# A change to a kernel

A Trainium2 kernel in raw Bass. Each change is traced through the code before it is run; then its result is given, and at the end why.

## The inputs

From the reference program:

~~~python
kernel_name = 'mk_flamingo_gated_d1_seqx_r8_20ba4e'
~~~

The reference program's inputs, by name, type and shape:

~~~text
x: float32 [1, 1024, 128]
ctx_768: float32 [1, 6404, 96]
g_xattn: float32 [1]
g_ffn: float32 [1]
L0_xattn_Wq: float32 [128, 128]
L0_xattn_bq: float32 [128]
L0_xattn_Wk: float32 [96, 128]
L0_xattn_bk: float32 [128]
L0_xattn_Wv: float32 [96, 128]
L0_xattn_bv: float32 [128]
L0_ffn_W1: float32 [8, 128, 512]
L0_ffn_b1: float32 [8, 512]
L0_ffn_W2: float32 [8, 512, 128]
L0_ffn_b2: float32 [8, 128]
L0_ffn_Wr: float32 [128, 8]
L0_ffn_br: float32 [8]
~~~

## The kernel

This version passes the check below. Parts that the changes do not touch are left out, as marked.

~~~python
import itertools
from contextlib import ExitStack
import concourse.bass as bass
from concourse import mybir
F32 = mybir.dt.float32
F32R = mybir.dt.float32r
I32 = mybir.dt.int32
U32 = mybir.dt.uint32
ALU = mybir.AluOpType
ACT = mybir.ActivationFunctionType
AX = mybir.AxisListType
P = 128
BANK = 512
BLOCK_TILES = [2, 3, 3]
NB = len(BLOCK_TILES)
FIRST_TILE = [sum(BLOCK_TILES[:b]) for b in range(NB)]
NATURAL_GROUP = 8
WINDOW = 4
LAG = 2
P_RING = 3
H_LAG = 3
H_RING = 4
# ... lines 23 to 29 stand in the diff
POST_PLACED = dict(limits=1, u_copy=2, project=3, gate=3, residual=3, stats=3, scale=4, turn=6, logits=7, shift=7, compare=8, exp=8,
                   equal=9, rank=9, choose=9, weights=10, count=11, offsets=11, slots=12, tiles=13, pick=14, share=16, gains=20)
POST_LAST = dict(u_copy=1, project=2, gate=2, residual=2, stats=4, lean=5, normalize=6, normalize_last=7, turn=8, split=9, logits=9,
# ... lines 33 to 44 left out
TURNED_BY_VECTOR = 9
# ... lines 46 to 50 left out
def attention_experts(nc, x, ctx, g_xattn, g_ffn, wq, bq, wk, bk, wv, bv, w1, b1, w2, b2, wr, br, out):
    _, NTOK, D = x.shape
    _, NKEY, C = ctx.shape
    HID = wq.shape[1]
    E, _, H = w1.shape
    NT = NTOK // P
    FULL = NKEY // P
    TAIL = NKEY - FULL * P
    NC = FULL + 1
    CA = C + 1
    NG = -(-NC // NATURAL_GROUP)
    NW = -(-NC // WINDOW)
    UNITS = -(-NC // 2)
    HC = H // P
    FU = E * HC
# ... lines 66 to 70 left out
    SPAN = SPAN_TILES * P
    SCALE = float(HID) ** -0.5
    MAXN = max(BLOCK_TILES) * P
    assert D == P and HID == P and H == HC * P and sum(BLOCK_TILES) == NT and TAIL > 0 and C == 96 and SPAN <= BANK
    assert NB == 3 and E * P <= 3 * SPAN
    xv = x.rearrange("a (p t) d -> p (a t) d", t=NT)
    outv = out.rearrange("a (p t) d -> p (a t) d", t=NT)
# ... lines 78 to 85 left out
    assert NMAX == NW and WINDOW * P == BANK and NB == 3
    STAGE_KEY = 2 * STAGE_UNITS * P
    ROUND_BLOCK = [0, 0, 1, 2]
# ... lines 89 to 93 left out
    assert STAGE_KEY % PASS[0] == 0 and ROUND_AT[1] + PLACES[1] < NMAX
    SLOTS = [(r, t, key, min(PASS[r], ROUND_KEYS[r][1] - key), ROUND_AT[r] + w)
             for r in range(ROUNDS) for w, key in enumerate(range(*ROUND_KEYS[r], PASS[r])) for t in range(BLOCK_TILES[ROUND_BLOCK[r]])]
# ... lines 97 to 103 stand in the diff
    def slots_at(b, i):
        if b == 0:
            at = SLOTS_UNTIL[0] + sum(FIRST_BLOCK_PASSES[0:i])
            return range(at, at + FIRST_BLOCK_PASSES[i])
        if b + 1 == NB or i > MAX_UNIT:
            return []
        n, places = SLOTS_UNTIL[3] - SLOTS_UNTIL[2], MAX_UNIT + 1
        return range(SLOTS_UNTIL[2] + i * n // places, SLOTS_UNTIL[2] + (i + 1) * n // places)
# ... lines 112 to 116 left out
    with ExitStack() as stack:
        def sb(name, shape, dt=F32):
            return stack.enter_context(nc.sbuf_tensor(name, shape, dt))
        def sem(name):
            return stack.enter_context(nc.semaphore(name))
# ... lines 122 to 141 left out
        assert W_SLOTS - W_RING == E // 2
# ... lines 143 to 150 left out
        NROW = E * HC + E
        rows = sb("rows", [NROW, P])
        cols = sb("cols", [P, NROW])
# ... lines 154 to 157 left out
        tanh_g = sb("tanh_g", [P, 2])
        minus_half = sb("minus_half", [P, NT])
        earlier = sb("earlier", [P, E, E])
        tok = sb("tok", [P, NT, D])
        norm = sb("norm", [P, NT, D])
        stats = sb("stats", [P, 2, NT, 6])
# ... lines 164 to 177 left out
        rsum = sb("rsum", [P, NT])
        gsum = sb("gsum", [P, NT])
        xT_hi = sb("xT_hi", [P, SPAN], F32R)
        xT_lo = sb("xT_lo", [P, SPAN], F32R)
        lg = sb("lg", [P, NT, E])
        lmax = sb("lmax", [P, NT])
        ld = sb("ld", [P, NT, E])
        le = sb("le", [P, NT, E])
        cmp_gt = sb("cmp_gt", [P, 3, E, E])
        cmp_eq = sb("cmp_eq", [P, 3, E, E])
        rank = sb("rank", [P, NT, E])
        esum = sb("esum", [P, NT])
        einv = sb("einv", [P, NT])
        picked = sb("picked", [P, NT, E])
        psumw = sb("psumw", [P, NT])
        pinv = sb("pinv", [P, NT])
        routed = sb("routed", [P, NT, E])
# ... lines 195 to 197 left out
        y_r = shared[:, SPAN:3 * SPAN].rearrange("p (k n) -> p k n", k=2)
# ... lines 199 to 206 left out
        assert 5 * SPAN + (X_SPARE + 2 * Y_RING) * P <= 6 * BANK
# ... lines 208 to 210 left out
        result = norm
        ctxT_f = [w_raw[:, r, k, :] for r in range(W_RING) for k in range(2)] + [shared[:, k * BANK:(k + 1) * BANK] for k in range(6)]
        assert H == BANK and SPAN <= BANK
# ... lines 214 to 221 left out
        both = sb("both", [P, PLACED, E])
# ... lines 223 to 233 left out
        expert_of = sb("expert_of", [1, LOADS])
        column_of = sb("column_of", [1, 2, LOADS], I32)
        picked_place = sb("picked_place", [P, TOP, PLACED, E])
# ... lines 237 to 242 stand in the diff
        ps = stack.enter_context(nc.psum_tensor("ps", [P, 8, BANK], F32))
        UNIT_BANKS = [ps[:, 0:2, :], ps[:, 2:4, :]]
        MPAIR = ps[:, 4:6, :]
        UB = [ps[:, 6, :], ps[:, 7, :]]
        UPAIR = ps[:, 6:8, :]
        small_in, x_in, w_consts_in = sem("small_in"), sem("x_in"), sem("w_consts_in")
        x_later_in = sem("x_later_in")
        ctx_in = [sem(f"ctx_in{g}") for g in range(NG)]
        w_in = [sem(f"w_in{r}") for r in range(W_SLOTS)]
        out_done = sem("out_done")
        ident_ready, pad_zeroed, ones_ready, earlier_ready, pool_step = sem("ident_ready"), sem("pad_zeroed"), sem("ones_ready"), sem("earlier_ready"), sem("pool_step")
        column_ready = sem("column_ready")
        small_turned, small_copied, tanh_ready = sem("small_turned"), sem("small_copied"), sem("tanh_ready")
        rows_turned, rows_copied, psum_ones = sem("rows_turned"), sem("rows_copied"), sem("psum_ones")
        fold_made, fold_copied = sem("fold_made"), sem("fold_copied")
        var_ready, rstd_ready, norm_ready, first_norm = sem("var_ready"), sem("rstd_ready"), sem("norm_ready"), sem("first_norm")
        x_turned, x_copied = sem("x_turned"), sem("x_copied")
        qk_made, q_lo_ready = sem("qk_made"), sem("q_lo_ready")
        ctx_turned, ctxT_hi_ready, ctxT_f_ready, ctxT_lo_ready = sem("ctx_turned"), sem("ctxT_hi_ready"), sem("ctxT_f_ready"), sem("ctxT_lo_ready")
        ctxT_lo_split, first_projected, first_copied, q_second_ready, drop_ready = sem("ctxT_lo_split"), sem("first_projected"), sem("first_copied"), sem("q_second_ready"), sem("drop_ready")
        ctx_hi_ready, ctx_lo_ready = sem("ctx_hi_ready"), sem("ctx_lo_ready")
        q_hi_ready = sem("q_hi_ready")
        max_scores, max_reduced, nmax_ready, max_row, row_ready = sem("max_scores"), sem("max_reduced"), sem("nmax_ready"), sem("max_row"), sem("row_ready")
        scores_ready, ex_ready, lo_ready, ex_used = sem("scores_ready"), sem("ex_ready"), sem("lo_ready"), sem("ex_used")
        pool_lo_ready = sem("pool_lo_ready")
        u_copied, projected, logits_ready, soft_in, exp_ready = sem("u_copied"), sem("projected"), sem("logits_ready"), sem("soft_in"), sem("exp_ready")
        xT_lo_ready, routed_ready, r_turned, r_copied = sem("xT_lo_ready"), sem("routed_ready"), sem("r_turned"), sem("r_copied")
        w1_hi_ready, w2_hi_ready, w_lo_ready = sem("w1_hi_ready"), sem("w2_hi_ready"), sem("w_lo_ready")
        below_ready, tables_ready, slots_zeroed, zeroes_in = sem("below_ready"), sem("tables_ready"), sem("slots_zeroed"), sem("zeroes_in")
        chosen_ready, rows_counted, columns_ready, slots_ready, gain_ready = sem("chosen_ready"), sem("rows_counted"), sem("columns_ready"), sem("slots_ready"), sem("gain_ready")
        rows_placed, bias_1_in, bias_2_in = sem("rows_placed"), sem("bias_1_in"), sem("bias_2_in")
        xs_in = [sem(f"xs_in{r}") for r in range(X_RING)]
        xs_turned, xs_hi_ready, xs_lo_ready = sem("xs_turned"), sem("xs_hi_ready"), sem("xs_lo_ready")
        hs_made, hs_summed, hs_turned, hs_hi_ready, hs_lo_ready = sem("hs_made"), sem("hs_summed"), sem("hs_turned"), sem("hs_hi_ready"), sem("hs_lo_ready")
        ys_made, ys_copied, ys_summed = sem("ys_made"), sem("ys_copied"), sem("ys_summed")
        ys_stored = [sem(f"ys_stored{r}") for r in range(Y_RING)]
        lean_ready, w1_lo_split, w2_lo_split = sem("lean_ready"), sem("w1_lo_split"), sem("w2_lo_split")
        rows_fetched, first_summed, placed_ready = sem("rows_fetched"), sem("first_summed"), sem("placed_ready")
        h_made, h_ready, h_lo_ready, h_used = sem("h_made"), sem("h_ready"), sem("h_lo_ready"), sem("h_used")
# ... lines 282 to 287 stand in the diff
        def tiles(b):
# ... lines 289 to 297 stand in the diff
        assert NW == TURNED_BY_VECTOR + 4
        def row_bank(r):
            return UB[1] if r == 1 else MPAIR[:, 0, :]
        def unit_scores(u, js):
            b = u // UNITS
            n = width(b)
            if b == 0:
                return ps[:, u % 2, 0:len(js) * n].rearrange("p (k n) -> p k n", n=n)
            return UNIT_BANKS[(u + 1) % 2][:, 0:len(js), 0:n]
        def max_home(s):
            if s < SLOTS_UNTIL[0]:
                return flat(UPAIR if s % 2 else MPAIR)
            if s < SLOTS_UNTIL[2]:
                return flat(MPAIR if s % 2 else UNIT_BANKS[1])
            return MPAIR[:, s % 2, :]
        assert UNITS % 2 == 0 and SLOTS_UNTIL[0] % 2 == 0 and 2 * width(0) == BANK
# ... lines 314 to 316 left out
                engine.wait_ge(pool_lo_ready, u - POOL_LO.start + 1)
            else:
                engine.wait_ge(lo_ready, u + 1 - (len(POOL_LO) if u >= UNITS else 0))
# ... lines 320 to 331 stand in the diff
            return slice(END_PARTS[part][0] * P, (END_PARTS[part][-1] + 1) * P)
        def step_at(b, i, name):
            return POST[b].get(name) == i
        def bank_of_hidden(u):
            return ps[:, [3, 2, 1, 0][u % 4], :]
        def hs_bank(j):
            return ps[:, 2 + j % 2, :]
        def hsT_bank(j):
            return ps[:, j % 2, :]
        def ys_bank(j):
            return ps[:, 4 + j % 2, 0:2 * P]
        XS_BANK = UB[1][:, 0:P]
        NB1 = BLOCK_TILES[PLACED_LAST]
        CHOICE = ps[:, 4, :]
# ... lines 346 to 355 left out
        assert bounds[9] <= BANK
        def y_bank(e):
            return ps[:, 4 + (e + SLOT_TILES) % 2, :]
# ... lines 359 to 363 left out
        assert H_RING == 4 and SPAN <= H and 2 * H + 3 * SPAN <= P_RING * 2 * MAXN
# ... lines 365 to 367 left out
        assert NB * UNITS % 2 == 0
        block = stack.enter_context(nc.Block())
        @block.sync
        def _(sync):
# ... lines 372 to 374 left out
            for g in range(NG):
# ... lines 376 to 378 left out
                if g == 0:
                    later = slice(BLOCK_TILES[0], NT)
                    sync.dma_start(tok[:, later, :], xv[:, later, :]).then_inc(x_later_in, 16)
# ... lines 382 to 389 left out
            sync.dma_start(rows[0:E * HC, :], b1.rearrange("e (c p) -> (e c) p", p=P)).then_inc(w_consts_in, 16)
            sync.dma_start(rows[E * HC:NROW, :], b2).then_inc(w_consts_in, 16)
            sync.wait_ge(ctxT_lo_ready, TURNED_BY_VECTOR)
# ... lines 393 to 417 left out
            def fetch_routing(e):
                if e == 0:
                    sync.wait_ge(r_stored, 16)
                if e >= 2:
                    sync.wait_ge(y_scaled, e - 1)
# ... lines 423 to 443 left out
            sync.dma_start(outv[:, 0:PLACED, :], result[:, 0:PLACED, :]).then_inc(out_done, 16)
            sync.wait_ge(result_ready, 1)
            sync.dma_start(outv[:, last_tiles(0), :], result[:, last_tiles(0), :]).then_inc(out_done, 16)
            sync.wait_ge(out_done, 16 * (1 + len(END_PARTS)))
        @block.gpsimd
        def _(pool):
            steps = [0]
            def step(ins):
                steps[0] += 1
                ins.then_inc(pool_step, 1)
                pool.wait_ge(pool_step, steps[0])
# ... lines 455 to 459 left out
            def inverse_deviation(k):
                which, b = k // NB, k % NB
                pool.wait_ge(var_ready, k + 1)
                nc.gpsimd.tensor_tensor(rstd[:, which, tiles(b)], veps[:, which, tiles(b)],
                                        minus_half[:, tiles(b)], ALU.pow).then_inc(rstd_ready, 1)
            def normalize(k):
                which, b = k // NB, k % NB
                pool.wait_ge(rstd_ready, k + 1)
                for t in range(FIRST_TILE[b], FIRST_TILE[b] + BLOCK_TILES[b]):
                    last = nc.gpsimd.tensor_scalar(norm[:, t, :], tok[:, t, :], mv[:, which, t, 0:1],
                                                   rstd[:, which, t:t + 1], ALU.subtract, ALU.mult)
                last.then_inc(norm_ready, 1)
            inverse_deviation(0)
            pool.wait_ge(first_norm, 1)
            last = TURNED_BY_VECTOR * BANK
            step(nc.gpsimd.memset(ctxT_hi[C:CA, last:NKEY].bitcast(F32), 1.0))
            step(nc.gpsimd.memset(ctxT_hi[C:CA, NKEY:NC * P].bitcast(F32), 0.0))
            nc.gpsimd.memset(ch[:, 0:FULL, C].bitcast(F32), 1.0)
# ... lines 478 to 485 stand in the diff
                keys = slice(js[0] * P, js[0] * P + n)
                pool.wait_ge(ctxT_f_ready, w + 1)
                nc.gpsimd.tensor_tensor(ctxT_lo[0:C, keys], ctxT_f[w % len(ctxT_f)][0:C, 0:n],
# ... lines 489 to 495 left out
                nc.gpsimd.tensor_tensor(cl[:, js[0]:js[-1] + 1, :], raw[:, js[0]:js[-1] + 1, :],
                                        hi.bitcast(F32), ALU.subtract).then_inc(ctx_lo_ready, 1)
            for w in range(0, 4):
# ... lines 499 to 513 stand in the diff
                pool.wait_ge(ex_ready, u + 1)
                pool.wait_ge(ex_used, u - P_RING + 1)
                nc.gpsimd.tensor_tensor(ex_pair(ex_lo, u % P_RING, js, n), ex_whole(u, js, n),
# ... lines 517 to 541 left out
            pool.wait_ge(ctxT_lo_ready, TURNED_BY_VECTOR)
            nc.gpsimd.memset(x_spare[:, 0, :], 0.0).then_inc(slots_zeroed, 1)
            inverse_deviation(NB)
            normalize(NB)
            inverse_deviation(NB + 1)
# ... lines 547 to 582 left out
            inverse_deviation(2 * NB - 1)
# ... lines 584 to 592 left out
            def add_output(e):
                pool.wait_ge(y_scaled, e + 1)
                if e > 1:
                    pool.wait_ge(y_added, e - 1)
                nc.gpsimd.tensor_tensor(acc, acc, y_r[:, e % 2, :], ALU.add).then_inc(y_added, 1)
# ... lines 598 to 600 left out
        def _(act):
# ... lines 602 to 605 left out
            nc.scalar.copy(wkqT[:, :], UB[1][:, 0:CA + P]).then_inc(small_copied, 1)
            act.wait_ge(fold_made, 1)
            nc.scalar.activation(mq_sb[:, :], UB[1][:, CA + P:2 * CA + P], ACT.Copy, scale=SCALE)
            nc.scalar.activation(bias_col[:, :], UB[1][0:CA, 2 * CA + P:2 * CA + P + 1], ACT.Copy,
                                 scale=SCALE).then_inc(fold_copied, 1)
            def copy_ctxT_hi(w):
                js = window_chunks(w)
                n = len(js) * P
                rows_ = CA if w < TURNED_BY_VECTOR else C
# ... lines 615 to 619 left out
            def copy_ctxT_whole(w):
                n = len(window_chunks(w)) * P
                nc.scalar.copy(ctxT_f[w][0:C, 0:n], window_bank(w)[0:C, 0:n]).then_inc(ctxT_f_ready, 1)
            def copy_x(b):
                act.wait_ge(x_turned, b + 1)
                nc.scalar.copy(xT[:, span(b)], x_home(b)[:, 0:width(b)]).then_inc(x_copied, 1)
            def copy_qk(b):
# ... lines 627 to 629 left out
                nc.scalar.activation(q_hi[:, span(b)], UB[1][0:CA, 0:width(b)], ACT.Identity,
                                     bias=bias_col[:, :]).then_inc(q_hi_ready, 1)
            copy_x(0)
# ... lines 633 to 637 left out
            for w in range(2, TURNED_BY_VECTOR - 1, 2):
                copy_ctxT_hi(w)
                copy_ctxT_hi(w + 1)
                copy_ctxT_whole(w)
# ... lines 642 to 648 stand in the diff
                for b, unit in TURN_X_UNIT.items():
                    if i == unit:
                        copy_x(b)
                for b, unit in QK_UNIT.items():
                    if i == unit:
# ... lines 654 to 656 left out
                if i == ROWS_UNIT:
                    act.wait_ge(rows_turned, 1)
                    nc.scalar.copy(cols[:, :], UB[1][:, 0:NROW]).then_inc(rows_copied, 1)
                    nc.scalar.activation(tanh_g[:, :], gates[:, :], ACT.Tanh).then_inc(tanh_ready, 1)
            def post(b, i):
                n = width(b)
                if step_at(b, i, "u_copy"):
                    act.wait_ge(ex_used, (b + 1) * UNITS)
                    n_u = n if b else 2 * n
                    nc.scalar.copy(u_sb[:, 0:n_u], UB[b % 2][0:CA, 0:n_u]).then_inc(u_copied, 1)
                if step_at(b, i, "first_copy"):
                    act.wait_ge(first_projected, 1)
                    nc.scalar.activation(first_share, UB[0][:, N0 * (HID + 1):N0 * (HID + 2)], ACT.Exp)
                    nc.scalar.copy(first_proj, UB[0][:, 0:N0 * (HID + 1)].rearrange("p (t h) -> p t h", h=HID + 1)).then_inc(first_copied, 1)
                if step_at(b, i, "normalize"):
                    act.wait_ge(lean_ready, 1)
                    for t in range(FIRST_TILE[b], NT - 1):
                        nc.scalar.activation(norm[:, t, :], tok[:, t, :], ACT.Identity, bias=lean[:, t:t + 1],
                                             scale=rstd[:, 1, t:t + 1])
                if step_at(b, i, "normalize_last"):
                    nc.scalar.activation(norm[:, NT - 1, :], tok[:, NT - 1, :], ACT.Identity, bias=lean[:, NT - 1:NT],
                                         scale=rstd[:, 1, NT - 1:NT]).then_inc(norm_ready, 1)
                if step_at(b, i, "turn"):
                    act.wait_ge(x_turned, NB + b + 1)
                    if b == NB - 1:
                        nc.scalar.copy(xT_hi[:, :], UB[b % 2][:, 0:n])
                    nc.scalar.copy(xT[:, span(b)], UB[b % 2][:, 0:n]).then_inc(x_copied, 1)
# ... lines 684 to 686 left out
                if step_at(b, i, "copy_r"):
                    act.wait_ge(r_turned, 1)
                    nc.scalar.copy(rT[:, :], UB[b % 2][0:E, 0:n]).then_inc(r_copied, 1)
                    act.wait_ge(r_copied, 1)
                    act.dma_start(r_dram[:, :], rT[:, :]).then_inc(r_stored, 16)
            def round_first(e):
                act.wait_ge(scores_ready, (NB - 1) * UNITS + ((e + 1) * HC - 1) // 2 + 1)
# ... lines 694 to 703 left out
            for b in range(NB):
                n = width(b)
                for i in range(UNITS):
# ... lines 707 to 714 left out
                    if u == POOL_LO.start:
                        act.wait_ge(ctxT_lo_ready, TURNED_BY_VECTOR)
# ... lines 717 to 722 left out
                    if b == NB - 1:
# ... lines 724 to 728 left out
                        for j, unit in enumerate(FIRST_SLOTS):
                            if i == unit:
# ... lines 731 to 743 left out
            def rectify(u):
                act.wait_ge(h_made, u + 1)
                if u >= H_RING:
                    act.wait_ge(h_used, u - H_RING + 1)
# ... lines 748 to 750 left out
                src = bank_of_hidden(u)[:, 0:SPAN]
                nc.scalar.activation(hid(ex_hi, u), src, ACT.Relu, bias=cols[:, u:u + 1])
                nc.scalar.activation(src, src, ACT.Relu, bias=cols[:, u:u + 1]).then_inc(h_ready, 1)
# ... lines 754 to 762 left out
            rectify(0)
            copy_slots(SLOT_TILES - 2)
            rectify(1)
# ... lines 766 to 771 stand in the diff
        def _(dve):
            steps = [0]
            def step(ins):
                steps[0] += 1
                ins.then_inc(dve_step, 1)
                dve.wait_ge(dve_step, steps[0])
            def statistics(which, b):
                for t in range(BLOCK_TILES[b]):
                    last = nc.vector.bn_stats(stats[:, which, FIRST_TILE[b] + t, :], tok[:, FIRST_TILE[b] + t, :])
                step(last)
                for t in range(BLOCK_TILES[b]):
                    last = nc.vector.bn_aggr(mv[:, which, FIRST_TILE[b] + t, :], stats[:, which, FIRST_TILE[b] + t, :])
                step(last)
                nc.vector.tensor_scalar(veps[:, which, tiles(b)], mv[:, which, tiles(b), 1], EPS, None,
                                        ALU.add).then_inc(var_ready, 1)
            def split_q(b):
                dve.wait_ge(q_hi_ready, b + 1)
                nc.vector.scalar_tensor_tensor(out=q_lo[:, span(b)], in0=UB[1][0:C, 0:width(b)],
                                               scalar=bias_col[0:C, :],
                                               in1=q_hi[0:C, span(b)].bitcast(F32), op0=ALU.add,
                                               op1=ALU.subtract).then_inc(q_lo_ready, 1)
# ... lines 793 to 797 left out
            def finish_max(r):
                ts = tiles(ROUND_BLOCK[r])
                dve.wait_ge(max_reduced, SLOTS_UNTIL[r])
                nc.vector.tensor_reduce(nmax[:, ts], pmax[:, ts, ROUND_AT[r]:ROUND_AT[r] + PLACES[r] + (1 if r == 1 else 0)], AX.X, ALU.max,
# ... lines 802 to 818 left out
            statistics(0, 0)
            dve.wait_ge(rstd_ready, 1)
            for t in range(BLOCK_TILES[0]):
# ... lines 822 to 830 stand in the diff
            finish_max(0)
            row_max(0)
            for w in range(TURNED_BY_VECTOR, NW - 1):
                split_window(w)
            def post(b, i):
                n, ts = width(b), tiles(b)
                nt = BLOCK_TILES[b]
                bank = UB[b % 2]
                proj = bank[:, 0:nt * (HID + 1)].rearrange("p (t h) -> p t h", h=HID + 1)
                if step_at(b, i, "gate"):
                    dve.wait_ge(projected, b + 1)
                    if b == 0:
                        for t in range(nt):
                            last = nc.vector.scalar_tensor_tensor(out=proj[:, t, :], in0=first_proj[:, t, :], scalar=first_share[:, t:t + 1],
                                                                  in1=proj[:, t, :], op0=ALU.mult, op1=ALU.add)
                        step(last)
                    step(nc.vector.reciprocal(rsum[:, ts], proj[:, :, HID]))
                    dve.wait_ge(tanh_ready, 1)
                    step(nc.vector.tensor_scalar(gsum[:, ts], rsum[:, ts], tanh_g[:, 0:1], None, ALU.mult))
                if step_at(b, i, "residual"):
                    for t in range(nt):
                        ft = FIRST_TILE[b] + t
                        last = nc.vector.scalar_tensor_tensor(out=tok[:, ft, :], in0=proj[:, t, 0:HID],
                                                              scalar=gsum[:, ft:ft + 1], in1=tok[:, ft, :],
                                                              op0=ALU.mult, op1=ALU.add)
                    step(last)
                if step_at(b, i, "stats"):
                    statistics(1, b)
                if step_at(b, i, "scale"):
                    dve.wait_ge(rstd_ready, NB + b + 1)
                    for t in range(nt):
                        ft = FIRST_TILE[b] + t
                        last = nc.vector.tensor_scalar(norm[:, ft, :], tok[:, ft, :], mv[:, 1, ft, 0:1], rstd[:, 1, ft:ft + 1],
                                                       ALU.subtract, ALU.mult)
                    last.then_inc(norm_ready, 1)
                if step_at(b, i, "lean"):
                    dve.wait_ge(rstd_ready, NB + b + 1)
                    nc.vector.scalar_tensor_tensor(out=lean[:, ts], in0=mv[:, 1, ts, 0], scalar=-1.0, in1=rstd[:, 1, ts],
                                                   op0=ALU.mult, op1=ALU.mult).then_inc(lean_ready, 1)
                if step_at(b, i, "split"):
                    dve.wait_ge(x_copied, NB + b + 1)
                    nc.vector.tensor_tensor(xT_lo[:, :], xT[:, span(b)], xT_hi[:, :].bitcast(F32),
                                            ALU.subtract).then_inc(xT_lo_ready, 1)
                if step_at(b, i, "shift"):
# ... lines 875 to 877 left out
                    bias = br_sb[:, :].unsqueeze(1).to_broadcast([P, nt, E])
                    from_ = lg[:, ts, :]
                    if b == PLACED_LAST:
                        from_ = lg_p
                        nc.vector.tensor_tensor(lg_p, logits, bias, ALU.add)
                    step(nc.vector.tensor_tensor(lg[:, ts, :], logits, bias, ALU.add))
                    step(nc.vector.tensor_reduce(lmax[:, ts], from_, AX.X, ALU.max))
                    nc.vector.tensor_tensor(ld[:, ts, :], from_,
                                            lmax[:, ts].unsqueeze(2).to_broadcast([P, nt, E]),
                                            ALU.subtract).then_inc(soft_in, 1)
                if step_at(b, i, "compare"):
                    own = lg[:, ts, :].unsqueeze(3).to_broadcast([P, nt, E, E])
                    other = (lg_p if b == PLACED_LAST else lg[:, ts, :]).unsqueeze(2).to_broadcast([P, nt, E, E])
# ... lines 891 to 915 left out
                if step_at(b, i, "share"):
                    nc.vector.tensor_tensor(routed[:, ts, :], picked[:, ts, :],
                                            pinv[:, ts].unsqueeze(2).to_broadcast([P, nt, E]),
                                            ALU.mult).then_inc(routed_ready, 1)
                if step_at(b, i, "choose"):
# ... lines 921 to 923 left out
                    nc.vector.tensor_scalar(both[:, ts, :], placed, float(TOP), None, ALU.is_lt).then_inc(chosen_ready, 1)
# ... lines 925 to 936 left out
                if step_at(b, i, "slots"):
# ... lines 938 to 942 left out
                    step(nc.vector.scalar_tensor_tensor(out=place, in0=first_of[:, :].unsqueeze(1).to_broadcast([P, PLACED, E]),
                                                        scalar=float(P), in1=place, op0=ALU.mult, op1=ALU.add))
                    step(nc.vector.tensor_tensor(picked_place[:, :, :, :], chosen[:, :, :, :],
                                                 place.unsqueeze(1).to_broadcast([P, TOP, PLACED, E]), ALU.mult))
                    step(nc.vector.tensor_reduce(slot_f, picked_place[:, :, :, :], AX.X, ALU.add))
                    nc.vector.tensor_copy(slot[:, :, :], slot_f).then_inc(slots_ready, 1)
                if step_at(b, i, "tiles"):
# ... lines 950 to 953 left out
                    nc.vector.tensor_scalar(column_of[:, 0, :], expert_of[:, :], E - 1.0, float(H), ALU.min, ALU.mult)
                    nc.vector.tensor_scalar(column_of[:, 1, :], expert_of[:, :], E - 1.0, float(P), ALU.min,
                                            ALU.mult).then_inc(columns_ready, 1)
                if step_at(b, i, "gains"):
                    dve.wait_ge(routed_ready, b + 1)
                    step(nc.vector.tensor_tensor(gain_of[:, :, :, :], chosen[:, :, :, :],
                                                 routed[:, 0:PLACED, :].unsqueeze(1).to_broadcast([P, TOP, PLACED, E]), ALU.mult))
                    step(nc.vector.tensor_reduce(gain[:, :, :], gain_of[:, :, :, :], AX.X, ALU.add))
                    nc.vector.tensor_scalar(gain[:, :, :], gain[:, :, :], tanh_g[:, 1:2], None, ALU.mult).then_inc(gain_ready, 1)
# ... lines 963 to 975 left out
            for b in range(NB):
                n = width(b)
                for i in range(UNITS):
# ... lines 979 to 999 left out
                    for e in range(E):
                        if b == NB - 1 and i == SPLIT_1.get(e):
                            split_first(e)
                        if b == NB - 1 and i == SPLIT_2.get(e):
# ... lines 1004 to 1009 stand in the diff
                        finish_max(b + 2)
                    for later, unit in SPLIT_UNIT.items():
                        if b == 0 and i == unit:
                            split_q(later)
                    if b:
                        post(b - 1, i)
                    if b == NB - 1:
                        for j, unit in enumerate(FIRST_SLOTS):
                            if i == unit:
# ... lines 1019 to 1048 left out
            def scale_output(e, part=None):
                cut = slice(0, SPAN) if part is None else end_columns(part)
                if not part:
                    dve.wait_ge(h_used, (e + 1) * HC)
                    dve.wait_ge(r_b_in[e % 2], 16 * (e // 2 + 1))
                    if e == 0:
                        dve.wait_ge(ys_summed, SLOT_TILES)
                    if e > 2:
                        dve.wait_ge(y_added, e - 2)
                dst = y_r[:, e % 2, cut] if e else acc
                nc.vector.scalar_tensor_tensor(out=dst, in0=y_bank(e)[:, cut],
                                               scalar=cols[:, E * HC + e:E * HC + e + 1],
                                               in1=r_b[:, e % 2, cut], op0=ALU.add, op1=ALU.mult).then_inc(y_scaled, 1)
            def gather_sum(k, t):
# ... lines 1063 to 1066 left out
                if k:
                    dve.wait_ge(first_summed, t + 1)
                summed = nc.vector.scalar_tensor_tensor(out=result[:, t, :], in0=fetched[:, t, k, :], scalar=gain[:, k, t:t + 1],
# ... lines 1070 to 1075 stand in the diff
                    scale_output(e - 1)
                dve.wait_ge(h_ready, u + 1)
                if u >= H_RING:
                    dve.wait_ge(h_used, u - H_RING + 1)
                nc.vector.tensor_tensor(hid(ex_lo, u), bank_of_hidden(u)[:, 0:SPAN], hid(ex_hi, u).bitcast(F32),
                                        ALU.subtract).then_inc(h_lo_ready, 1)
                if u % HC == H_LAG and e > 0 and u < FU - 1:
                    scale_output(e - 1)
                if GATHER_UNIT <= u < GATHER_UNIT + TOP * PLACED:
                    gather_sum(*divmod(u - GATHER_UNIT, PLACED))
            for piece, base in enumerate((tok, result)):
                dve.wait_ge(sum_turned, piece + 1)
# ... lines 1088 to 1100 stand in the diff
            pe.wait_ge(ident_ready, 1)
            def keep_warm(n, bank):
                for _ in range(n):
                    nc.tensor.transpose(bank[:, 0:P], ident[:, :], ident[:, :])
            keep_warm(WARM_UP, MPAIR[:, 0, :])
            pe.wait_ge(small_in, 4 * 16)
            nc.tensor.transpose(UB[1][:, 0:CA], wk_sb[:, :], ident[0:CA, 0:CA])
            nc.tensor.transpose(UB[1][:, CA:CA + P], wq_sb[:, :], ident[:, :]).then_inc(small_turned, 1)
            keep_warm(WARM_FOLD, MPAIR[:, 0, :])
# ... lines 1110 to 1116 stand in the diff
                if 4 <= w < TURNED_BY_VECTOR:
                    pe.wait_ge(ctxT_f_ready, w - 3)
                elif w >= TURNED_BY_VECTOR + 2:
                    pe.wait_ge(max_reduced, SLOTS_UNTIL[0] - (NW - 1 - w))
                elif w >= TURNED_BY_VECTOR:
                    pe.wait_ge(ctxT_f_ready, w - 2)
                for k, j in enumerate(js):
                    last = nc.tensor.transpose(window_bank(w)[0:C, k * P:(k + 1) * P], raw[:, j, :], ident[:, :])
                last.then_inc(ctx_turned, 1)
            def turn_x(which, b, bank):
                if which == 0 and b == 0:
                    pe.wait_ge(first_norm, 1)
                else:
                    pe.wait_ge(norm_ready, which * NB + b)
                for t in range(BLOCK_TILES[b]):
                    last = nc.tensor.transpose(bank[:, t * P:(t + 1) * P], norm[:, FIRST_TILE[b] + t, :], ident[:, :])
                last.then_inc(x_turned, 1)
            def make_qk(b):
                dst = UB[1][0:CA, 0:width(b)]
                pe.wait_ge(fold_copied, 1)
                pe.wait_ge(x_copied, b + 1)
                nc.tensor.matmul(dst, mq_sb[:, :], xT[:, span(b)], start=True, stop=True).then_inc(qk_made, 1)
            def score_for_max(s):
# ... lines 1140 to 1144 left out
                elif s == 1:
                    pe.wait_ge(q_lo_ready, 1)
                if r in (1, 3) and s <= SLOTS_UNTIL[r - 1] + 1:
                    pe.wait_ge(row_ready, r)
                if SLOTS_UNTIL[0] <= s <= SLOTS_UNTIL[0] + 1:
                    pe.wait_ge(ctxT_lo_split, s - SLOTS_UNTIL[0] + 2)
                pe.wait_ge(ctxT_hi_ready, (key + w - 1) // BANK + 1)
                if key + w > TURNED_BY_VECTOR * BANK:
# ... lines 1153 to 1158 left out
                last.then_inc(max_scores, 1)
            def turn_max(r):
                b = ROUND_BLOCK[r]
# ... lines 1162 to 1168 stand in the diff
                                            start=True, stop=True)
                last.then_inc(max_row, 1)
            turn_x(0, 0, x_home(0))
# ... lines 1172 to 1189 stand in the diff
                turn_window(w)
            def beside_first_block(i):
# ... lines 1192 to 1197 stand in the diff
                        make_qk(b)
                if i == SECOND_ROW_UNIT:
                    turn_max(1)
                if i == ROWS_UNIT:
                    pe.wait_ge(w_consts_in, 8 * 16)
                    pe.wait_ge(row_ready, 2)
                    nc.tensor.transpose(UB[1][:, 0:NROW], rows[:, :], ident[0:NROW, 0:NROW]).then_inc(rows_turned, 1)
            def scores(b, i):
                u = b * UNITS + i
                n = width(b)
                if i == 0 or u == STAGE_UNITS:
                    pe.wait_ge(row_ready, round_of(b, i) + 1)
                    pe.wait_ge(q_lo_ready, b + 1)
                if b == 0:
                    window = unit_chunks(i)[-1] // WINDOW
                    if window < TURNED_BY_VECTOR:
                        pe.wait_ge(ctxT_lo_ready, window + 1)
                    else:
                        pe.wait_ge(ctxT_lo_split, window + 1 - TURNED_BY_VECTOR)
# ... lines 1217 to 1223 stand in the diff
                    else:
                        wait_lo(pe, u - 2)
                for k, j in enumerate(unit_chunks(i)):
# ... lines 1227 to 1232 left out
            def values(b, i):
# ... lines 1234 to 1237 left out
                dst = UB[b % 2][:, n:2 * n] if stage else UB[b % 2][:, 0:n]
                first, final = {0: (0, 2 * STAGE_UNITS - 1), 1: (2 * STAGE_UNITS, NC - 1)}.get(round_of(b, i), (0, NC - 1))
                wait_lo(pe, u)
                if u == 0:
                    pe.wait_ge(ctxT_lo_split, NW - TURNED_BY_VECTOR)
# ... lines 1243 to 1248 left out
                if i == 0 and b == 1:
                    pe.wait_ge(rows_copied, 1)
# ... lines 1251 to 1257 left out
            def post(b, i):
                n, nt = width(b), BLOCK_TILES[b]
                bank = UB[b % 2]
# ... lines 1261 to 1279 left out
                if step_at(b, i, "turn"):
                    turn_x(1, b, bank)
                if step_at(b, i, "logits"):
                    pe.wait_ge(x_copied, NB + b + 1)
# ... lines 1284 to 1397 left out
            def expert_out(u):
                e, c = divmod(u, HC)
                pe.wait_ge(h_lo_ready, u + 1)
                if c == 0:
                    if e < 2:
                        pe.wait_ge(ys_copied, SLOT_TILES - 1 + e)
                    else:
                        pe.wait_ge(y_scaled, e - 1)
                dst = y_bank(e)[:, 0:SPAN]
# ... lines 1407 to 1409 left out
                nc.tensor.matmul(dst, w2_lo[:, e, c, :], hi, start=False, stop=(c == HC - 1)).then_inc(h_used, 1)
            def turn_sum(experts, bank):
                pe.wait_ge(y_added, experts - 1)
# ... lines 1413 to 1415 left out
            def turn_expert(e, tiles_, bank, done):
                for t in tiles_:
                    at = (t - tiles_[0]) * P
                    last = nc.tensor.transpose(bank[:, at:at + P], y_r[:, e % 2, t * P:(t + 1) * P], ident[:, :])
# ... lines 1420 to 1430 left out
            for v in range(3, FU + H_LAG):
                if v < FU:
                    hidden(v)
                if v == FU - 1:
                    turn_sum(E - 2, UB[1])
                if v == FU + H_LAG - 1:
                    pe.wait_ge(y_scaled, E - 1)
# ... lines 1438 to 1444 stand in the diff
        'L0_ffn_br']
_OUTS = [((1, 1024, 128), 'float32')]
def kernel(**inputs):
# ... lines 1448 to 1464 left out
~~~

## The check

Each version is built for the chip and then run in the instruction-level simulator with its race detector on. The run must end, and the outputs must be finite and agree with the reference within bounds. A version can fail by a data race, a semaphore race, a deadlock, NaN or inf, wrong values, a read of memory that it has not written, or a refusal by the build. The simulator fills memory that was never written with NaN and refuses most reads of bytes that still belong to an earlier tile.

## Change 1, to the kernel above

~~~diff
--- before.py
+++ after.py
@@ -23,7 +23,6 @@
 W_RING = 2
 WARM_UP = 10
 WARM_FOLD = 4
-WARM_NORM = 6
 EPS = 1e-5
 POST_FIRST = dict(u_copy=3, project=5, first_copy=6, project_second=7, gate=7, residual=8, stats=9, turn=13, logits=14, shift=15, compare=16, exp=17,
                   equal=18, rank=18, choose=19, weights=20, pick=21, share=23)
@@ -97,7 +96,7 @@
     SLOTS_UNTIL = [sum(PLACES[k] * BLOCK_TILES[ROUND_BLOCK[k]] for k in range(r + 1)) for r in range(ROUNDS)]
     MAX_UNIT = UNITS - 3
     ROW_UNIT = UNITS - 1
-    FIRST_BLOCK_PASSES = [0, 1, 1, 0, 1, 1, 1, 1, 1, 1, 1, 0, 1, 1, 1, 2, 2, 2, 2, 2, 2, 2, 2, 1, 0, 0]
+    FIRST_BLOCK_PASSES = [0, 1, 1, 0, 1, 1, 1, 1, 1, 1, 0, 0, 1, 1, 2, 2, 2, 2, 2, 2, 2, 2, 2, 1, 0, 0]
     assert len(FIRST_BLOCK_PASSES) == UNITS
     assert sum(FIRST_BLOCK_PASSES) == SLOTS_UNTIL[2] - SLOTS_UNTIL[0]
     assert sum(FIRST_BLOCK_PASSES[0:SECOND_ROW_UNIT - 1]) >= SLOTS_UNTIL[1] - SLOTS_UNTIL[0]
@@ -237,6 +236,7 @@
         slot = sb("slot", [P, TOP, PLACED], U32)
         gain_of = sb("gain_of", [P, TOP, PLACED, E])
         gain = sb("gain", [P, TOP, PLACED])
+        last_gain = sb("last_gain", [P, 1])
         r_dram = nc.dram_tensor("routing", [E, SPAN], F32).ap()
         x_slots = nc.dram_tensor("x_slots", [SLOT_TILES * P, D], F32).ap()
         y_slots = nc.dram_tensor("y_slots", [SLOT_TILES * P, D], F32).ap()
@@ -282,6 +282,7 @@
         r_stored, y_scaled, y_added = sem("r_stored"), sem("y_scaled"), sem("y_added")
         r_b_in = [sem("r_b_in0"), sem("r_b_in1")]
         sum_turned, y_turned, result_ready = sem("sum_turned"), sem("y_turned"), sem("result_ready")
+        last_copied = sem("last_copied")
         dve_step = sem("dve_step")
         def width(b):
             return BLOCK_TILES[b] * P
@@ -289,9 +290,10 @@
             return slice(FIRST_TILE[b], FIRST_TILE[b] + BLOCK_TILES[b])
         def span(b):
             return slice(FIRST_TILE[b] * P, (FIRST_TILE[b] + BLOCK_TILES[b]) * P)
-        QK_UNIT = {1: 1, 2: 8}
-        TURN_X_UNIT = {2: 6}
-        SPLIT_UNIT = {1: 2, 2: 9}
+        QK_UNIT = {1: 8, 2: 17}
+        TURN_X_UNIT = {1: 6, 2: 15}
+        STATISTICS_UNIT = {1: 3, 2: 10}
+        SPLIT_UNIT = {1: 9, 2: 18}
         ROWS_UNIT = SECOND_ROW_UNIT + 2
         def window_bank(w):
             return ps[:, [2, 3, 5, 6][w - TURNED_BY_VECTOR] if w >= TURNED_BY_VECTOR else w % 4, :]
@@ -320,12 +322,13 @@
         def ex_whole(u, js, n):
             return shared[:, E * P + (u % P_RING) * 2 * P * BLOCK_TILES[0]:][:, 0:len(js) * n].rearrange("p (k n) -> p k n", n=n)
         def x_home(b):
-            return [UB[0], ps[:, TURNED_BY_VECTOR % 4, :], UB[1]][b]
+            return UB[1] if b else UB[0]
         def flat(pair):
             return pair.rearrange("p k n -> p (k n)")
         assert max(POST_FIRST.values()) < UNITS and max(POST_PLACED.values()) < UNITS and max(POST_LAST.values()) < SLOT_TILES
         LAST_TILES = slice(FIRST_TILE[-1], NT)
         END_PARTS = [range(0, SPAN_TILES - 1), range(SPAN_TILES - 1, SPAN_TILES)]
+        assert len(END_PARTS) == 2
         def last_tiles(part):
             return slice(FIRST_TILE[-1] + END_PARTS[part][0], FIRST_TILE[-1] + END_PARTS[part][-1] + 1)
         def end_columns(part):
@@ -478,8 +481,6 @@
             step(nc.gpsimd.memset(ch[:, FULL, C:CA].bitcast(F32), 0.0))
             nc.gpsimd.memset(ch[0:TAIL, FULL, C:CA].bitcast(F32), 1.0).then_inc(ones_ready, 1)
             pool.wait_ge(ones_ready, 1)
-            inverse_deviation(1)
-            normalize(1)
             def split_ctxT(w):
                 js = window_chunks(w)
                 n = len(js) * P
@@ -499,15 +500,17 @@
                 split_ctxT(w)
             for g in range(0, 2):
                 split_ctx(g)
-            inverse_deviation(2)
-            normalize(2)
             for w in range(4, 7):
                 split_ctxT(w)
+            inverse_deviation(1)
+            normalize(1)
             split_ctx(2)
             for w in range(7, TURNED_BY_VECTOR):
                 split_ctxT(w)
             for g in range(3, NG):
                 split_ctx(g)
+            inverse_deviation(2)
+            normalize(2)
             for u in POOL_LO:
                 js = unit_chunks(u)
                 n = width(0)
@@ -642,7 +645,6 @@
                 copy_ctxT_whole(w + 1)
             copy_ctxT_hi(TURNED_BY_VECTOR - 1)
             copy_ctxT_whole(TURNED_BY_VECTOR - 1)
-            copy_x(1)
             for w in range(TURNED_BY_VECTOR, NW):
                 copy_ctxT_hi(w)
             def beside_first_block(i):
@@ -766,6 +768,10 @@
             copy_slots(SLOT_TILES - 1)
             for u in range(2, FU):
                 rectify(u)
+            act.wait_ge(h_used, FU)
+            act.wait_ge(y_added, E - 3)
+            nc.scalar.activation(y_r[:, (E - 1) % 2, end_columns(1)], y_bank(E - 1)[:, end_columns(1)], ACT.Identity,
+                                 bias=cols[:, E * HC + E - 1:E * HC + E]).then_inc(last_copied, 1)
             act.wait_ge(result_ready, len(END_PARTS))
             act.dma_start(outv[:, last_tiles(1), :], result[:, last_tiles(1), :]).then_inc(out_done, 16)
         @block.vector
@@ -822,9 +828,6 @@
                 last = nc.vector.tensor_scalar(norm[:, t, :], tok[:, t, :], mv[:, 0, t, 0:1], rstd[:, 0, t:t + 1],
                                                ALU.subtract, ALU.mult)
             last.then_inc(first_norm, 1)
-            dve.wait_ge(x_later_in, 16)
-            statistics(0, 1)
-            statistics(0, 2)
             split_q(0)
             for s in range(SLOTS_UNTIL[0]):
                 reduce_max(s)
@@ -1004,6 +1007,10 @@
                             split_second(e)
                     if b == 0 and i == 0:
                         split_window(NW - 1)
+                    for later, unit in STATISTICS_UNIT.items():
+                        if b == 0 and i == unit:
+                            dve.wait_ge(x_later_in, 16)
+                            statistics(0, later)
                     if b == 0 and i == SECOND_ROW_UNIT - 2:
                         finish_max(1)
                     if b + 1 < NB and i == MAX_UNIT:
@@ -1070,6 +1077,7 @@
                                                         in1=result[:, t, :] if k else tok[:, t, :],
                                                         op0=ALU.mult, op1=ALU.add)
                 summed.then_inc(placed_ready if k else first_summed, 1)
+            step(nc.vector.tensor_scalar(last_gain[:, :], routed[:, NT - 1, E - 1:E], tanh_g[:, 1:2], None, ALU.mult))
             for u in range(FU):
                 e = u // HC
                 if u == FU - 1:
@@ -1088,13 +1096,12 @@
                 src = UB[1 - piece][:, 0:SPAN].rearrange("p (t d) -> p t d", d=P)
                 step(nc.vector.scalar_tensor_tensor(out=result[:, LAST_TILES, :], in0=src, scalar=tanh_g[:, 1:2],
                                                     in1=base[:, LAST_TILES, :], op0=ALU.mult, op1=ALU.add))
-            for part in range(len(END_PARTS)):
-                scale_output(E - 1, part)
+            scale_output(E - 1, 0)
             for part, turned in enumerate(END_PARTS):
                 dve.wait_ge(y_turned, part + 1)
                 src = ps[:, part, 0:len(turned) * P].rearrange("p (t d) -> p t d", d=P)
                 ts = last_tiles(part)
-                nc.vector.scalar_tensor_tensor(out=result[:, ts, :], in0=src, scalar=tanh_g[:, 1:2],
+                nc.vector.scalar_tensor_tensor(out=result[:, ts, :], in0=src, scalar=last_gain[:, :] if part else tanh_g[:, 1:2],
                                                in1=result[:, ts, :], op0=ALU.mult, op1=ALU.add).then_inc(result_ready, 1)
         @block.tensor
         def _(pe):
@@ -1110,7 +1117,6 @@
             pe.wait_ge(small_copied, 1)
             nc.tensor.matmul(UB[1][:, CA + P:2 * CA + P], wqT, wkT, start=True, stop=True)
             nc.tensor.matmul(UB[1][0:CA, 2 * CA + P:2 * CA + P + 1], wkT, bq_sb[:, :], start=True, stop=True).then_inc(fold_made, 1)
-            keep_warm(WARM_NORM, MPAIR[:, 0, :])
             def turn_window(w):
                 js = window_chunks(w)
                 pe.wait_ge(ctx_in[js[0] // NATURAL_GROUP], 16 if js[-1] < FULL else 32)
@@ -1162,7 +1168,7 @@
                 pe.wait_ge(nmax_ready, r + 1)
                 pe.wait_ge(max_reduced, SLOTS_UNTIL[r])
                 if r == 1:
-                    pe.wait_ge(q_lo_ready, NB)
+                    pe.wait_ge(q_lo_ready, 2)
                 for t in range(BLOCK_TILES[b]):
                     ft = FIRST_TILE[b] + t
                     last = nc.tensor.matmul(row_bank(r)[C:CA, t * P:(t + 1) * P], nmax[:, ft:ft + 1], ident[:, :],
@@ -1172,18 +1178,10 @@
             turn_window(0)
             turn_window(1)
             make_qk(0)
-            for w in range(2, 4):
-                turn_window(w)
             for s in range(SLOTS_UNTIL[0]):
                 score_for_max(s)
-                w = 4 + s
-                if s % 2 and w < TURNED_BY_VECTOR:
-                    turn_window(w - 1)
-                    turn_window(w)
-            turn_window(TURNED_BY_VECTOR - 1)
-            pe.wait_ge(ctxT_f_ready, TURNED_BY_VECTOR - 3)
-            turn_x(0, 1, x_home(1))
-            for w in range(TURNED_BY_VECTOR, NW - 2):
+                turn_window(s + 2)
+            for w in range(SLOTS_UNTIL[0] + 2, NW - 2):
                 turn_window(w)
             turn_max(0)
             for w in range(NW - 2, NW):
@@ -1192,6 +1190,8 @@
                 for b, unit in TURN_X_UNIT.items():
                     if i == unit:
                         pe.wait_ge(q_lo_ready, b)
+                        if unit > ROWS_UNIT:
+                            pe.wait_ge(rows_copied, 1)
                         turn_x(0, b, x_home(b))
                 for b, unit in QK_UNIT.items():
                     if i == unit:
@@ -1217,7 +1217,6 @@
                 q = q_second[:, :] if round_of(b, i) == 1 else q_hi[:, span(b)]
                 if u < 2:
                     pe.wait_ge(ctxT_f_ready, TURNED_BY_VECTOR)
-                    pe.wait_ge(x_copied, 2)
                 if u >= 2 and u != UNITS:
                     if u - 2 in POOL_LO:
                         pe.wait_ge(ex_ready, u - 1)
@@ -1438,7 +1437,10 @@
                     turn_expert(E - 2, range(SPAN_TILES), UB[0], sum_turned)
                 expert_out(v - H_LAG)
             for part, turned in enumerate(END_PARTS):
-                pe.wait_ge(y_scaled, E + part)
+                if part:
+                    pe.wait_ge(last_copied, 1)
+                else:
+                    pe.wait_ge(y_scaled, E)
                 turn_expert(E - 1, turned, ps[:, part, :], y_turned)
 _INS = ['x', 'ctx_768', 'g_xattn', 'g_ffn', 'L0_xattn_Wq', 'L0_xattn_bq', 'L0_xattn_Wk', 'L0_xattn_bk',
         'L0_xattn_Wv', 'L0_xattn_bv', 'L0_ffn_W1', 'L0_ffn_b1', 'L0_ffn_W2', 'L0_ffn_b2', 'L0_ffn_Wr',
~~~

### Trace

1. Diff in order.
 - `WARM_NORM` and its `keep_warm` go (PE, bank 4).
 - `FIRST_BLOCK_PASSES` is redistributed.
 - New SBUF `last_gain` [P,1] and semaphore `last_copied`.
 - `QK_UNIT`, `TURN_X_UNIT`, `SPLIT_UNIT` move; `STATISTICS_UNIT` is new.
 - `x_home(1)` moves from bank 1 to UB[1] (bank 7).
 - An assert on `END_PARTS`.
 - Pool: `inverse_deviation/normalize` of blocks 1, 2 move later.
 - ACT: the early `copy_x(1)` goes; a final Identity activation is added.
 - DVE: the early statistics move to units 3 and 10; `last_gain` is computed; scaling of part 1 goes; the last sum has a new scalar.
 - PE: `turn_max(1)` waits `q_lo_ready` 2 instead of 3; windows are turned one per max slot; a `rows_copied` wait is added; `x_copied` 2 goes; part 1 waits `last_copied`.

2. Passes list. New: 4 entries (0,1,1,0), six 1s, two 0s, two 1s, nine 2s, 1, 0, 0: 26 entries, sum 2+6+2+18+1 = 29. Old: 2+7+3+16+1 = 29. Both asserts on length and sum hold. Through index 9 both lists sum to 8, so a prefix ending there is unchanged.

3. PE windows. NW = 9+4 = 13. The lines giving PASS are omitted; 1024-key passes with 6 slots in round 0 fit the 29 slots and the two-bank homes, an inference. Slots 0,1 need windows 0,1; 2,3 need 2,3; 4,5 need 4,5. New issue: after s=0..5, windows 2..7; then `range(8, 11)`, `turn_max(0)`, then 11, 12. Before s=2, windows 2 and 3 are turned; before s=4, 4 and 5 are. Window 4 reuses bank 0 behind `ctxT_f_ready` 1, window 7 bank 3 behind 4, window 8 bank 0 behind 5, window 10 bank 3 behind 8 (window 7 copied). ACT's loop copies hi 2, hi 3, whole 2, whole 3, so it never needs a window PE holds behind those same copies. Windows 11, 12 (banks 5, 6) wait for the reduces of slots 4 and 5. This closes under the inferred counts.

4. Bank 1 without `x_copied` 2. Could unit 1's scores overwrite a live x? `x_home(1)` is now bank 7, and `ctxT_f_ready` 9 still protects windows in banks 0 and 1.

5. Pool order. It does split_ctxT 0..6 and split_ctx 0,1, then waits `var_ready` 2, which DVE gives at unit 3. Can DVE reach unit 3? Unit 3 uses chunks 6, 7 (window 1, group 0), already split by pool. PE's unit 6 `turn_x(0,1)` waits `norm_ready` 1; scores through unit 6 need window 3, values through it group 1. Both precede the pool wait. Group 2 starts at unit 8, after it.

6. The second pool wait, `var_ready` 3, comes at DVE unit 10, before the `POOL_LO` units. Where `POOL_LO` starts is left out. A very early start would let PE block in values on `pool_lo_ready` before DVE reaches unit 10. Windows and groups for all units are already done by then, so only that constant matters; no printed line shows a cycle. PE's `turn_x(0,2)` at 15 is later than 10. `var_ready` counts stay in order (k = 0, 1, 2), and `norm_ready` 1, 2, then 3 for `turn_x(1,0)`.

7. Bank 7 through block 0. Slot 5 was reduced before `turn_max(0)`. Unit 6 writes x1 after `q_lo_ready` 1. Unit 8's `make_qk(1)` overwrites after `x_copied` 2. DVE splits at 9. Since the pass prefix must reach 8, SECOND_ROW_UNIT is at least 11, after that split; `turn_max(1)` waits `q_lo_ready` 2. Rows follow two units later behind `row_ready` 2. Unit 15 turns x2 after `rows_copied` if ROWS_UNIT is 13 or 14, as a row due before the second stage suggests. Then qk2 at 17 behind `x_copied` 3, split at 18.

8. Removed wait `q_lo_ready` 3: what keeps `values(1,0)` off bank 7 while `split_q(2)` reads? `scores(1,0)` waits `row_ready` 3, made by DVE after `finish_max(2)` at MAX_UNIT = 23, behind unit 18 on a strict FIFO. ACT's qk read precedes `q_hi_ready` 3, on which that split waited. Ordered.

9. `last_gain`. It reads `routed[:, 7, E-1]` and `tanh_g[:, 1:2]`, [P,1] in SBUF, legal for tensor_scalar. `routed` comes from DVE's `share`, with no fresh wait on `routed_ready`. The Trainium skill's VectorE page warns that a same-engine read needs more than the DRAIN: a semaphore or an intervening op. The post of the last block runs in the slot loop, whose DVE work precedes this line; its lines are omitted. The file itself orders an unstepped `lg_p` write through the stepped `lg` that follows. No immediate back-to-back read is shown. Its own `step` orders its later reader.

10. Last output. ACT waits `h_used` FU and `y_added` E-3. `add_output(e)` brings `y_added` to e, so expert E-3, the previous holder of slot (E-1)%2, is consumed; `scale_output` uses the same count. ACT writes columns 256..383, DVE 0..255: disjoint. Bias `cols[:, ...]` is [P,1]. Algebra: formerly ((y+b2)·r) transposed, times tanh; now (y+b2) transposed, times r·tanh per token partition. Tile 7 is END_PARTS[1], so src and `last_gain` agree.

11. Counts. Part 0 scaling makes `y_scaled` E; PE turns it to bank 0, then waits `last_copied` 1 for bank 1. No printed wait needs E+1. `result_ready` reaches 2 and ACT's DMA follows. No cycle: ACT's copy depends only on earlier PE and pool work.

12. PSUM conflict? ACT's activation and DVE's `scale_output(E-1, 0)` both read `y_bank(E-1)`, and no wait separates them. The Trainium skill's PSUM page says even two reads of one bank and quadrant by different engines collide on the chip. This is a real hardware hazard. Neither access writes that bank, so neither can change the other's data in an ordering analysis; the check described is a simulator with a race detector, and whether it counts read pairs is not shown.

13. Weighing. Waits and values close where printed; hidden are `POOL_LO` and the slot loop. The riskiest access is ACT's new read of `y_bank(E-1)` beside DVE's, its writes closed by `act.wait_ge(h_used, FU)`. A pass is forecast, the read pair being the main doubt.

Verdict before the run: it passes the check (chance of passing: 70 in 100).

### Result

The version failed with a data race.

~~~text
PsumBankConflict: PSUM bank conflict (core 0): DVE READ(ps) and the earlier Activation READ(ps) both use PSUM bank 4, partitions 0-31, and nothing orders them: the earlier instruction is Activation instruction #341 and engine DVE is only synchronized with Activation instructions through #340.
Prior Instruction I-1438 : ACT Activation wait:S[y_added]>=5 out=[dt.float32@shared_set+1024:[[3072, 128], [1, 128]]] in=[dt.float32@ps_set+2304:[[4096, 128], [1, 128]], dt.float32@cols_set+39:[[40, 128], [1, 1]], 1, 0] func=ActivationFunctionType.Identity  update:S[last_copied]++1
Current Instruction I-2455 : DVE TensorScalarPtr wait:S[y_added]>=5 out=[dt.float32@shared_set+768:[[3072, 128], [1, 256]]] in=[dt.float32@ps_set+2048:[[4096, 128], [1, 256]], dt.float32@cols_set+39:[[40, 128], [1, 1]], dt.float32@shared_set+1536:[[3072, 128], [1, 256]]] op0=AluOpType.add reverse0=False op1=AluOpType.mult reverse1=False apply_transpose=False is_tensor_scalar_addr=False is_scalar_tensor_tensor=True is_tensor_tensor_scan=False negate_second_output=False  update:S[y_scaled]++1
~~~

## Trying a fix

Step 12 found it: the prior instruction, I-1438, is ACT's new Identity read of `y_bank(E - 1)`; the current one, I-2455, is DVE's `scale_output(E - 1, 0)`. Both use bank 4, partitions 0-31. DVE must wait for `last_copied`; ACT can run first, beside DVE's preceding sum.

~~~diff
--- before.py
+++ after.py
@@ -1097,4 +1097,5 @@
                 step(nc.vector.scalar_tensor_tensor(out=result[:, LAST_TILES, :], in0=src, scalar=tanh_g[:, 1:2],
                                                     in1=base[:, LAST_TILES, :], op0=ALU.mult, op1=ALU.add))
+            dve.wait_ge(last_copied, 1)
             scale_output(E - 1, 0)
             for part, turned in enumerate(END_PARTS):
~~~

`last_copied` rises only when ACT's read completes, so DVE's read of bank 4 follows it. No cycle arises: ACT needs `h_used` FU and `y_added` E-3, and PE and Pool reach both from DVE work placed before the new wait. The count 1 is also what PE awaits. The columns written to `y_r` stay disjoint, and the later turns use banks 0 and 1. The remaining risk is a fault in the output tail that the stop hid. Chance of passing: 92 in 100.

The patched version passed the check.

The pass confirms that DVE's wait orders the two reads of bank 4; on a chip the patched version was not run. It cures the fault and keeps the change. It gives up one overlap: part 0's scaling no longer runs beside ACT's copy. "DVE must wait for `last_copied`" is too strong: ACT waiting for `y_scaled` E before its activation would order the pair too, a placement that no run tested.

## Why change 1 failed

The rule that decides stands in the Trainium skill's PSUM page: two engines on one bank and quadrant must be ordered, even for reads of disjoint columns. A shared wait on `h_used` and `y_added` releases both engines and orders neither against the other. Before the change, DVE alone scaled both parts through `for part in range(len(END_PARTS))`, so one engine read the bank.

A chip would be harmed when the reads overlap: that page measured `PSUM_COLLISION` on ScalarE-read against VectorE-read, with colliding readers mostly getting wrong data. This kernel on a chip: not run.

The trace in hindsight. Step 12 found the exact pair and that "no wait separates them", then went wrong: "Neither access writes that bank, so neither can change the other's data in an ordering analysis". The PSUM page it cited says that reads against reads collide, disjoint columns included, and that the readers mostly get wrong data. The step also left open whether the checker counts read pairs; the message shows that it does.

What showed it beforehand: `act.wait_ge(h_used, FU)` and `act.wait_ge(y_added, E - 3)` beside DVE's `(e + 1) * HC` and `e - 2`, which are the same values for e = E - 1, with neither a DVE wait on `last_copied` nor an ACT wait on `y_scaled` E.

Step 10 checked disjointness only for the SBUF destination; that part is right. Step 13 named the read pair as the main doubt and still forecast a pass; the `h_used` wait it cites orders PE's writes before ACT's read, not the two readers. Step 7's "must reach 8" is not derived from printed constants.

To carry over. When a change gives a second engine an access to a PSUM bank, as here where part of an evacuation moves from VectorE to ScalarE, look for an order between the two engines' accesses to the same bank and quadrant, reads as well as writes; disjoint columns and a shared wait on the producer do not order them.
